# A change to a kernel

A Trainium2 kernel in Tile. Each change is traced through the code before it is run; then its result is given, and at the end why.

## The inputs

The reference program's inputs, by name, type and shape:

~~~text
L0_attn_x: float32 [4, 1024, 256]
L0_attn_w_qkv: float32 [768, 256]
L0_attn_w_proj: float32 [256, 256]
L0_attn_b_proj: float32 [256]
L0_attn_q_gamma: float32 [16]
L0_attn_q_beta: float32 [16]
L0_attn_k_gamma: float32 [16]
L0_attn_k_beta: float32 [16]
L0_ffn_w_gate: int32 [768, 256]
L0_ffn_w_up: int32 [768, 256]
L0_ffn_w_down: int32 [256, 768]
L1_attn_w_qkv: float32 [256, 768]
L1_attn_w_out: float32 [256, 256]
L1_attn_head_scales: float32 [8]
L1_ffn_norm_weight: float32 [256]
L1_ffn_router_weight: float32 [16, 256]
L1_ffn_router_bias: float32 [16]
L1_ffn_fc1_weight: float32 [12, 1024, 256]
L1_ffn_fc1_bias: float32 [12, 1024]
L1_ffn_fc2_weight: float32 [12, 256, 1024]
L1_ffn_fc2_bias: float32 [12, 256]
L1_ffn_constant_vectors: float32 [2, 256]
~~~

## The kernel

This version passes the check below. Parts that the changes do not touch are left out, as marked.

~~~python
from contextlib import ExitStack
import numpy as np
import concourse.bass as bass
import concourse.tile as tile
from concourse import mybir
from concourse._compat import with_exitstack
from concourse.masks import make_identity
F32 = mybir.dt.float32
BF16 = mybir.dt.bfloat16
I32 = mybir.dt.int32
AF = mybir.ActivationFunctionType
ALU = mybir.AluOpType
# ... lines 13 to 15 left out
P = 128
B, S, C = 4, 1024, 256
N = B * S
NT = N // P
# ... lines 20 to 24 left out
ECH = CAP // P
# ... lines 26 to 29 left out
def postln_layers_kernel(ctx: ExitStack, tc: tile.TileContext, a: dict, out: bass.AP):
# ... lines 31 to 56 left out
    before = const.tile([P, P], F32, name="before")
# ... lines 58 to 67 left out
    tok_i = const.tile([P, NT], I32, name="tok_i")
    nc.gpsimd.iota(tok_i, pattern=[[P, NT]], base=0, channel_multiplier=1)
    none_f = const.tile([P, 2, NT], F32, name="none_f")
# ... lines 71 to 82 left out
    def inv_std(work, var, n, name, rs=None):
        if rs is None:
            rs = work.tile([P, n], F32, tag="rstd", bufs=4, name=f"rs_{name}")
        nc.gpsimd.tensor_scalar(rs, var, 1e-5, None, ALU.add)
        nc.gpsimd.tensor_tensor(rs, rs, neg_half.to_broadcast([P, n]), ALU.pow)
        return rs
    def normalise(x, mean, rs):
        nc.vector.tensor_scalar(x, x, mean, rs, ALU.subtract, ALU.mult)
    with ExitStack() as main:
# ... lines 92 to 110 left out
        def flush():
            while due:
# ... lines 113 to 321 left out
        class Maxima:
# ... lines 323 to 359 left out
            def rotate(self, n=None):
                while n is None or n > 0:
# ... lines 362 to 407 left out
                    self.av = ps_av.tile([P, 512], F32, tag="av", name=f"av0_{self.b}_{self.g}_{qb}")
# ... lines 409 to 443 left out
        def add_residual(b, t, ps, name):
            if t % 2 == 0:
                mvs[b] = act.tile([P, 2, 2], F32, tag="mv", bufs=4, name=f"mv_{name}_{b}_{t}")
            x, mv = xs[b, t], mvs[b]
# ... lines 448 to 450 left out
            nc.vector.bn_aggr(mv[:, t % 2], st)
            if t % 2:
                key = (b, t // 2)
                def root():
                    rs = inv_std(act, mv[:, :, 1], 2, f"{name}_{b}_{t}")
                    if name == "a1":
# ... lines 457 to 459 left out
                        nc.gpsimd.tensor_tensor(rr, rs, rs, ALU.mult)
                        nc.gpsimd.tensor_tensor(rr, rr, mv[:, :, 1], ALU.mult)
                        inv_std(act, rr, 2, f"rms_{b}_{t}", rr)
                    def rows():
                        for i in range(2):
                            normalise(xs[b, t - 1 + i], mv[:, i, 0:1], rs[:, i : i + 1])
# ... lines 466 to 514 left out
        def ffn0(b):
# ... lines 516 to 518 left out
            def gate_up(j, f, big):
# ... lines 520 to 522 left out
                for i, w in enumerate((wg, wu)):
# ... lines 524 to 583 left out
        def dispatch(b, big, part=None):
# ... lines 585 to 597 left out
            def choose(k):
                assert (b, (first + n) // 2 - 1) in routed
                lg = logits()
                if k == 0:
                    t = late_tile(b, [P, 2, ROW], F32, "xn", 10, f"oh_{name}").rearrange("p i d -> p (i d)")
                    for i, key in enumerate((("oh", 0), ("oh", 1), "both", "cum")):
# ... lines 604 to 627 left out
                nc.vector.tensor_scalar(v["at"], ei, float(CAP), float(NSLOT), ALU.mult, ALU.add)
                nc.vector.tensor_tensor(v["at"], v["at"], none, ALU.subtract)
# ... lines 630 to 638 left out
            def slots():
                pk, keep, w = v["pk"], v["keep"], v["w"]
                none = none_f[:, :, rows]
                for k, scr in enumerate((logits(), v["cum"])):
# ... lines 643 to 647 left out
                nc.vector.tensor_tensor(pk, pk, v["at"], ALU.add)
# ... lines 649 to 660 left out
            def shares():
                v["we"] = we = act.tile([P, n, 3], F32, tag="v_we", bufs=3, name=f"we_{name}")
                wo = v["oh", 1][:, :, 1:4]
                for k, t in enumerate((we, wo)):
# ... lines 665 to 721 left out
        must = mybir.DependencyInfo(mybir.DependencyClass.Sync, mybir.DependencyReason.DATA)
        def load_rows(e, dm):
            n = ECH if e else 1
            for c in range(0, ECH, n):
# ... lines 726 to 805 left out
        class Attend1:
# ... lines 807 to 842 left out
            def values(self, i):
# ... lines 844 to 847 left out
                        ps_av.tile([P, 512], F32, tag="av", name=f"av1_{self.b}_{self.g}_{qb}"),
                        ps_m.tile([P, 512], F32, tag="m", name=f"dn1_{self.b}_{self.g}_{qb}"),
                    )
                for k, av in enumerate(self.av):
# ... lines 852 to 876 left out
        def first_units(b):
            oq0[b] = act.tile([P, TB, C], F32, tag="oq", bufs=2, name=f"oq0_{b}")
            last = None
            for g in range(G0):
# ... lines 881 to 883 left out
                for i in range(16):
                    for hp in range(2):
                        then = []
                        for j in range(2):
                            if mx is not None:
                                then += [at.head(i, 2 * hp + j), mx.head(i, 2 * (1 - hp) + j)]
                            elif hp == 0:
# ... lines 891 to 893 left out
                        if hp == 0:
                            if i > 0:
                                at.values(i - 1)
                            elif last is not None:
                                last.values(15)
                            if i == 3:
                                groups[n].turn(0, 1, name="a")
                            if i == 5 and last is not None:
                                last.unload(1)
# ... lines 903 to 918 left out
                last = at
            last.values(15)
            def end(big):
                last.unload(1, big)
            ends[b] = end
        def second_units(b):
# ... lines 925 to 932 left out
            last, to_turn = None, []
            for n in many:
# ... lines 935 to 948 left out
                if last is not None:
                    at[last[0]].values(last[1])
                last = sc
                for g, h in turns:
                    mx[g].turn(h)
                while todo:
# ... lines 955 to 957 left out
            at[last[0]].values(last[1])
        def weave(units, n, pieces, big, mid=(), at=0, side=(), side_at=0, rate=1):
            mid, side = list(mid), list(side)
            done, total = 0, len(pieces) + len(mid)
            for u, _ in enumerate(units):
# ... lines 963 to 971 left out
                while left and (done < total * (u + 1) // n):
# ... lines 973 to 980 left out
        def straight(pieces):
            for k, piece in enumerate(pieces):
# ... lines 983 to 1052 left out
        def empty_slots(e):
            if e < 0:
                empty["z"] = z = act.tile([P, ECH, ROW], F32, tag="hT", bufs=1, name="empty")
                nc.gpsimd.memset(z, 0.0)
                none = act.tile([P, ECH], I32, tag="v_none", bufs=1, name="none")
                nc.gpsimd.iota(none, pattern=[[P, ECH]], base=N, channel_multiplier=1)
                nc.gpsimd.tensor_copy(z[:, :, ROW - 1].bitcast(I32), none)
            elif e < EM:
# ... lines 1061 to 1070 left out
        for k, i in enumerate((0, 2, 4, 6, 1, 3, 5, 7, *range(8, 16))):
# ... lines 1072 to 1150 left out
        weave(second_units(2), 29, first_end(3) + ffn0(3), True)
        out2, (tu2, lo2) = out_project1(2), route(2)
        proj, out3, (tu, lo) = project1(3), out_project1(3), route(3)
        straight(proj[:4] + out2[:1] + proj[4:8] + out2[1:2])
        steps2, rows2, ends2, sends2, sums2 = dispatch(2, True)
        steps3, rows3, ends3, sends3, sums3 = dispatch(3, True, 0)
        plan = [
            [out2[2], proj[8]],
            [out2[3], proj[9]],
            [proj[10], proj[11]],
            [proj[12], tu2[0]],
            [proj[13], proj[14]],
            [proj[15], lo2[0]],
            [tu2[1]],
            [lo2[1]],
            [tu2[2]],
            [lo2[2]],
            [tu2[3]],
            [lo2[3]],
        ]
        plan = [[lambda p=p: p(True) for p in ps] for ps in plan] + [[] for _ in range(17)]
        plan[12] += steps2[:1]
        plan[13] += steps2[1:2]
        plan[14] += steps2[2:3] + steps2[4:5]
        plan[15] += steps2[3:4] + steps2[5:6] + rows2[:1]
        plan[16] += steps2[6:7] + rows2[1:3]
        plan[17] += steps2[7:8] + ends2 + sums2[:1] + rows2[3:4]
        plan[18] += rows2[4:6]
        plan[19] += rows2[6:8]
        for u, step in enumerate(sends2):
            plan[18 + u].append(step)
        for u, step in enumerate(sums2[1:]):
            plan[20 + u // 3].append(step)
        for u, p in ((16, out3[0]), (17, out3[1]), (19, tu[0]), (20, lo[0]), (20, tu[1]), (21, lo[1])):
            plan[u].append(lambda p=p: p(True))
        plan[22] += steps3[:1]
        plan[23] += steps3[1:2]
        plan[24] += steps3[2:3] + steps3[4:5]
        plan[25] += steps3[3:4] + steps3[5:6] + rows3[:1]
        plan[26] += steps3[6:7] + rows3[1:3]
        plan[27] += steps3[7:8] + ends3 + sums3[:1] + rows3[3:]
        plan[28] += sends3[:1]
        for u, _ in enumerate(second_units(3)):
            tick()
            for fn in plan[u]:
                fn()
        for _ in range(3):
            tick()
        out3[2](True)
        tick()
        out3[3](True)
        tick()
        tu[2](True)
        tick()
        lo[2](True)
        tu[3](True)
        lo[3](True)
        assert not due
        steps, rows, ends_, sends, sums = dispatch(3, True, 1)
        for step in sends3[1:] + steps[:5] + rows[:1] + steps[5:] + ends_ + rows[1:] + sends:
            step()
        nc.scalar.activation(spacer2, ones[:, 0:1], AF.Gelu)
        dm0 = tail.tile([P, ECH, ROW], F32, name="dm0")
        load_rows(0, dm0)
        for step in sums3[1:] + sums:
            step()
    ps_big = ctx.enter_context(tc.tile_pool(name="ps_ph", bufs=2, space=PSUM))
    ps_av = ctx.enter_context(tc.tile_pool(name="ps_py", bufs=2, space=PSUM))
    ps_m = ctx.enter_context(tc.tile_pool(name="ps_pt", bufs=2, space=PSUM))
    mo = ctx.enter_context(tc.tile_pool(name="mo", bufs=1))
    GRP = 4
    stored, normed = [], []
    def load_result(t0):
        x = mo.tile([P, GRP, C], F32, tag="xo", bufs=NT // GRP, name=f"xo_{t0}")
        ins = nc.sync.dma_start(x, acc_rows[:, t0 : t0 + GRP, :])
        for other in added[EM - 2]:
            tc.add_manual_dep(ins.ins, other.name, must, reason="the experts' rows")
        return x
    def moments(x, mv, name):
        st = mo.tile([P, 6], F32, tag="bnst", bufs=4, name=f"st_o_{name}")
        nc.vector.bn_stats(st, x)
        nc.vector.bn_aggr(mv, st)
    def statistics(x, t0):
        mv = mo.tile([P, GRP, 2], F32, tag="mvo", bufs=4, name=f"mvo_{t0}")
        for t in range(GRP):
            moments(x[:, t], mv[:, t], t0 + t)
        rs = inv_std(mo, mv[:, :, 1], GRP, f"o_{t0}")
        sh = mo.tile([P, GRP], F32, tag="sho", bufs=4, name=f"sho_{t0}")
        nc.gpsimd.tensor_scalar(sh, mv[:, :, 0], -1.0, None, ALU.mult)
        nc.gpsimd.tensor_tensor(sh, sh, rs, ALU.mult)
        normed.append((x, mv, rs, sh, t0))
    def finish():
        x, mv, rs, sh, t0 = normed.pop(0)
        for t in range(GRP):
            if t == GRP - 1:
                normalise(x[:, t], mv[:, t, 0:1], rs[:, t : t + 1])
            else:
                nc.scalar.activation(x[:, t], x[:, t], AF.Identity, bias=sh[:, t : t + 1], scale=rs[:, t : t + 1])
        to = out[t0 * P : (t0 + GRP) * P, :].rearrange("(t p) d -> p t d", p=P)
        stored.append(nc.sync.dma_start(to, x).ins)
    def fill_empty(e, dm):
        one = mo.tile([P, ROW], F32, tag="one", bufs=1, name=f"one_{e}")
        ins = nc.sync.dma_start(one, disp_d[e * CAP, :].partition_broadcast(P))
        for other in sent:
            tc.add_manual_dep(ins.ins, other.name, must, reason="rows of all tokens")
        to, gap, away = [mo.tile([P, ECH], F32, tag=n, bufs=1, name=f"{n}_{e}") for n in ("to", "gap", "away")]
        first = mo.tile([P, 1], F32, tag="first", bufs=1, name=f"first_{e}")
        to_i = mo.tile([P, ECH], I32, tag="to_i", bufs=2, name=f"to_i_{e}")
        nc.vector.tensor_copy(first, one[:, C + 3 : C + 4].bitcast(I32))
        nc.vector.tensor_scalar(first, first, float(N - 1), None, ALU.min)
        nc.vector.tensor_copy(to, dm[:, :, C + 3].bitcast(I32))
        nc.vector.tensor_scalar(gap, to, float(N), None, ALU.is_ge)
        for c in range(ECH):
            nc.vector.scalar_tensor_tensor(
                dm[:, c, : C + 3], one[:, : C + 3], gap[:, c : c + 1], dm[:, c, : C + 3], ALU.mult, ALU.add
            )
        nc.vector.tensor_scalar(away, to, first, -1.0, ALU.subtract, ALU.mult)
        nc.vector.tensor_tensor(away, away, gap, ALU.mult)
        nc.vector.tensor_tensor(to_i, to, away, ALU.add)
        return to_i
    added = [[]]
    rows, dmTs, ws = {0: dm0}, {}, {}
    def turn_rows(e):
        dm = rows[e]
        pool, tag = (mo, dict(tag="dmT", bufs=2)) if e else (tail, {})
        dmTs[e] = dmT = pool.tile([P, 2, CAP], F32, name=f"dmT_{e}", **tag)
        ws[e] = w = mo.tile([P, ECH], F32, tag="w", bufs=2, name=f"w_{e}")
        nc.vector.scalar_tensor_tensor(w, dm[:, :, C], float(e - EM), dm[:, :, C + 1], ALU.is_equal, ALU.mult)
        nc.vector.tensor_tensor(w, w, dm[:, :, C + 2], ALU.add)
        for c in range(2):
            transpose_to(
                dmT[:, c, :].rearrange("p (n q) -> p n q", n=ECH),
                lambda i: dm[:, i, c * P : (c + 1) * P],
                ps_m,
                f"ptd_{e}_{c}",
                nc.scalar.copy,
            )
    placed = []
    def place(e, c):
        nc.gpsimd.memset(spacer, 0.0)
        ins = nc.gpsimd.indirect_dma_start(
            out=out,
            out_offset=bass.IndirectOffsetOnAxis(ap=to_is[e][:, c : c + 1], axis=0),
            in_=xls[e][:, c, :],
            in_offset=None,
        )
        for other in stored + placed[-1:]:
            tc.add_manual_dep(ins.ins, other.name, must, reason="the rows' last form")
        placed.append(ins.ins)
    to_is, xls = {}, {}
    turn_rows(0)
    for e in range(EM):
        last = e == EM - 1
        near = e >= EM - 2
        f1, f2 = loaded[e]
        dm, dmT = rows[e], dmTs[e]
        hT = mo.tile([P, FF1 // P, CAP], F32, tag="hTm", bufs=2, name=f"hTm_{e}")
        if near:
            xls[e] = mo.tile([P, ECH, C], F32, tag="xl", bufs=2, name=f"xl_{e}")
            for c in range(ECH):
                ins = nc.gpsimd.indirect_dma_start(
                    out=xls[e][:, c, :],
                    out_offset=None,
                    in_=acc_d,
                    in_offset=bass.IndirectOffsetOnAxis(ap=to_is[e][:, c : c + 1], axis=0),
# ... lines 1316 to 1321 stand in the diff
            ph = ps_big.tile([P, S], F32, tag="big", name=f"ph_{e}_{f}")
            for i in range(2):
                for c in range(2):
                    nc.tensor.matmul(
                        ph[:, i * CAP : (i + 1) * CAP],
                        f1[:, c, (f + i) * P : (f + i + 1) * P],
                        dmT[:, c, :],
                        start=c == 0,
                        stop=c == 1,
                    )
            for i in range(2):
                nc.scalar.activation(
                    hT[:, f + i, :], ph[:, i * CAP : (i + 1) * CAP], AF.Gelu, bias=b1[:, e, f + i : f + i + 1]
                )
            if f == 0 and not last:
                if 0 < e:
                    loaded.append(load_expert(e + 1, nc.scalar))
                rows[e + 1] = mo.tile([P, ECH, ROW], F32, tag="dm", bufs=2, name=f"dm_{e + 1}")
                load_rows(e + 1, rows[e + 1])
# ... lines 1341 to 1351 stand in the diff
            if c == ECH - 1 and not last:
                turn_rows(e + 1)
            py = ps_av.tile([P, 512], F32, tag="av", name=f"py_{e}_{c}")
            for f in range(FF1 // P):
                nc.tensor.matmul(py[:, :C], hT[:, f, c * P : (c + 1) * P], f2[:, f, :], start=f == 0, stop=f == FF1 // P - 1)
            w = ws[e][:, c : c + 1]
            nc.vector.tensor_tensor(yo[:, c, :], py[:, :C], b2[:, e, :], ALU.add)
            if not last:
                nc.vector.tensor_scalar_mul(yo[:, c, :], yo[:, c, :], w)
                nc.gpsimd.memset(spacer, 0.0)
                ins = nc.gpsimd.indirect_dma_start(
                    out=acc_d,
                    out_offset=bass.IndirectOffsetOnAxis(ap=dm[:, c, C + 3 : C + 4].bitcast(I32), axis=0),
                    in_=yo[:, c, :],
                    in_offset=None,
                    compute_op=ALU.add,
                )
                for other in added[e + 1]:
                    tc.declare_no_dep(ins.ins, other, reason="different rows")
                for other in added[e] if e else based:
                    tc.add_manual_dep(ins.ins, other.name, must, reason="the same rows")
                added[e + 1].append(ins.ins)
            if near:
                x = xls[e][:, c, :]
                if last:
                    nc.vector.scalar_tensor_tensor(x, yo[:, c, :], w, x, ALU.mult, ALU.add)
                else:
                    nc.vector.tensor_tensor(x, yo[:, c, :], x, ALU.add)
                mv = mo.tile([P, 2], F32, tag="mvl", bufs=2, name=f"mvl_{e}_{c}")
                moments(x, mv, f"{e}_{c}")
                rs = inv_std(mo, mv[:, 1:2], 1, f"l_{e}_{c}")
# ... lines 1383 to 1391 stand in the diff
    x = np.asarray(i["L0_attn_x"]).reshape(N, C)
    half = D0 // 2
    inv_freq = f(1.0) / np.power(f(10000.0), np.arange(half, dtype=f) / f(half))
    ang = np.outer(np.arange(S, dtype=f), inv_freq).astype(f)
    cos, sin = np.cos(ang).astype(f), np.sin(ang).astype(f)
    dirs = np.array([[(h >> 2 & 1) * 2 - 1, (h >> 1 & 1) * 2 - 1, (h & 1) * 2 - 1] for h in range(H1)], f)
    dirs = (dirs / np.sqrt(f(3.0))).astype(f)
    w1 = np.asarray(i["L1_attn_w_qkv"])
    w0 = np.asarray(i["L0_attn_w_qkv"]).T
    w0 = np.concatenate([w0[:, k : k + C // 2] for k in (0, C, C // 2, C + C // 2)] + [w0[:, 2 * C :]], 1)
    arrays = {
        "x": x,
        "xT": x.T,
        "w0qkv": w0,
        "w0p": np.asarray(i["L0_attn_w_proj"]).T,
        "b0p": np.asarray(i["L0_attn_b_proj"]),
        "gamma": np.concatenate([np.asarray(i["L0_attn_q_gamma"]), np.asarray(i["L0_attn_k_gamma"])]),
        "beta": np.concatenate([np.asarray(i["L0_attn_q_beta"]), np.asarray(i["L0_attn_k_beta"])]),
        "cos": np.concatenate([cos, cos], 1),
        "sin": np.concatenate([-sin, sin], 1),
        "wg": np.asarray(i["L0_ffn_w_gate"]).T,
        "wu": np.asarray(i["L0_ffn_w_up"]).T,
        "wd": np.asarray(i["L0_ffn_w_down"]).T,
        "w1q": w1[:, :C],
        "w1k": w1[:, C : 2 * C],
        "w1v": w1[:, 2 * C :],
        "w1o": np.asarray(i["L1_attn_w_out"]),
        "hs": np.asarray(i["L1_attn_head_scales"]),
        "dirs": dirs.reshape(-1),
        "nw": np.asarray(i["L1_ffn_norm_weight"]),
        "nwc": np.asarray(i["L1_ffn_norm_weight"]).reshape(2, P).T,
        "wr": np.asarray(i["L1_ffn_router_weight"]).T,
        "rb": np.asarray(i["L1_ffn_router_bias"]),
        "fc1": np.asarray(i["L1_ffn_fc1_weight"]).transpose(0, 2, 1),
        "b1": np.asarray(i["L1_ffn_fc1_bias"]).reshape(EM, FF1 // P, P).transpose(2, 0, 1).reshape(P, -1),
        "fc2": np.asarray(i["L1_ffn_fc2_weight"]).transpose(0, 2, 1),
        "b2": np.asarray(i["L1_ffn_fc2_bias"]).reshape(-1),
        "cv": np.asarray(i["L1_ffn_constant_vectors"]).reshape(-1),
    }
    return {k: np.ascontiguousarray(v) for k, v in arrays.items()}
def kernel(**inputs):
    import concourse.bacc as bacc
    from concourse.bass_utils import run_bass_kernel_spmd
    nc = bacc.Bacc("TRN2", target_bir_lowering=False, num_devices=1)
    arrays = _arrays(inputs)
    aps = {
        k: nc.dram_tensor(f"in_{k}", v.shape, mybir.dt.from_np(v.dtype), kind="ExternalInput").ap()
        for k, v in arrays.items()
    }
    out = nc.dram_tensor("out_0", (N, C), F32, kind="ExternalOutput").ap()
    with tile.TileContext(nc) as tc:
        postln_layers_kernel(tc, aps, out)
    r = run_bass_kernel_spmd(nc, [{f"in_{k}": v for k, v in arrays.items()}], core_ids=[0])
    return r.results[0]["out_0"].reshape(B, S, C)
~~~

## The check

Each version is built for the chip and then run in the instruction-level simulator with its race detector on. The run must end, and the outputs must be finite and agree with the reference within bounds. A version can fail by a data race, a semaphore race, a deadlock, NaN or inf, wrong values, a read of memory that it has not written, or a refusal by the build. The simulator fills memory that was never written with NaN and refuses most reads of bytes that still belong to an earlier tile. Tile gives a tile its slot at its first write; tiles of one tag take their slots in the order in which the code first writes them, while other ready work may be reordered; a deadlock over slots is found when the kernel is built.

## Change 1, to the kernel above

~~~diff
--- before.py
+++ after.py
@@ -1316,6 +1316,9 @@
                 )
                 for other in added[e]:
                     tc.add_manual_dep(ins.ins, other.name, must, reason="the same rows")
+        if last:
+            for c in range(ECH):
+                place(e - 1, c)
         if near and not last:
             xo = [load_result(t0) for t0 in range(0, NT, GRP)]
         for f in range(0, FF1 // P, 2):
@@ -1341,11 +1344,10 @@
         if e >= EM - 3 and not last:
             to_is[e + 1] = fill_empty(e + 1, rows[e + 1])
         if near and not last:
-            for k, x in enumerate(xo):
-                statistics(x, k * GRP)
+            for k in range(5):
+                statistics(xo[k], k * GRP)
                 if k:
                     finish()
-            finish()
         yo = mo.tile([P, ECH, C], F32, tag="yo", bufs=2, name=f"yo_{e}")
         added.append([])
         for c in range(ECH):
@@ -1383,9 +1385,10 @@
                 normalise(x, mv[:, 0:1], rs)
                 if last:
                     place(e, c)
-        if near and not last:
-            for c in range(ECH):
-                place(e, c)
+                elif c < 3:
+                    statistics(xo[5 + c], (5 + c) * GRP)
+        while normed:
+            finish()
     ordered.close()
 def _arrays(i):
     f = np.float32
~~~

### Trace

1. The diff, hunk by hunk.
 - Hunk 1: at the head of the last expert's iteration, after its gather of `xls[e]`, it adds `place(e - 1, c)` for each c in `range(ECH)`. This touches `out` in DRAM, `to_is[e-1]`, `xls[e-1]`, `spacer` and `placed`.
 - Hunk 2: at e = EM-2, `statistics` runs for xo[0..4] only, with `finish` after k = 1..4, and the trailing `finish()` goes. Tags mvo, rstd, sho and bnst are touched.
 - Hunk 3: the place loop at the end of e = EM-2 goes. Inside the c loop, non-last, c < 3 calls `statistics(xo[5 + c], ...)`, and after the loop `while normed: finish()` runs.

2. Are all eight groups covered? NT = 4096/128 = 32 and GRP = 4, so xo has 8 entries, t0 = 0, 4, ..., 28. Hunk 2 handles k = 0..4, hunk 3 handles 5, 6, 7, provided c reaches 2. ECH = CAP // P has its CAP line left out. `ph` is [P, S] with S = 1024 and holds `i * CAP : (i + 1) * CAP` for i < 2, in two-bank tiles; CAP = 512 fits one bank per matmul and gives ECH = 4. `transpose_to` with n=ECH into a ps_m tile of 512 columns fits as well. With ECH = 4, c = 0, 1, 2 run, so groups 5, 6, 7 are done.

3. Where does the `elif` attach? The context is `if last: place(e, c)` under `if near:`, after `normalise(x, mv[:, 0:1], rs)`. The `elif c < 3` therefore runs only for e = EM-2, where `xo` was assigned by `if near and not last`. The name holds.

4. `normed` by hand: k=0 appends (1). k=1 appends (2), finish leaves 1. The same for k=2, 3, 4, leaving group 4 pending. Then c = 0, 1, 2 append 5, 6, 7, giving four pending; `while normed` drains groups 4, 5, 6, 7. In total eight finishes, eight `stored` entries. At other e, `normed` is empty and the loop is idle.

5. Slots: can four pending groups deadlock? mvo and sho have bufs=4: groups 4..7 hold exactly four slots, and groups 0..3 were released by their finishes, which precede in code. Tag rstd is shared in pool mo at bufs=4: `inv_std(mo, ...)` is called by `statistics` and by `inv_std(mo, mv[:, 1:2], 1, f"l_{e}_{c}")`.
 Order of first writes after group 4: l_0, o_20, l_1, o_24, l_2, o_28, l_3. Group 4's rs (o_16) is live until its finish after the c loop. Sequence: o_16, l_0, o_20, l_1 take four slots; l_0 frees when `normalise` for c=0 ends. o_24 takes l_0's slot. l_2 needs a slot: live are o_16, o_20, o_24, and l_1, released after its normalise. l_2 takes l_1's slot. Then o_28 needs l_2's slot after its normalise: live o_16, o_20, o_24, o_28 all wait for `finish`.

6. l_3 at c = 3: `rs = inv_std(mo, mv[:, 1:2], 1, ...)` is first written before any finish of groups 4 to 7 in code. All four rstd slots are held by o_16, o_20, o_24, o_28, whose last readers are the activations and `normalise` in `finish()`, issued in code after the c loop. Does the scheduler escape by running finish first? The finish for group 4 reads o_16, already written, on ScalarE with `sh` and on VectorE by `normalise`. These do not depend on l_3's values.
 On VectorE and GpSimd, other ready work may be reordered, so the finishes may be taken ahead while l_3's first write waits for a slot. The slot order binds only first writes of one tag; finish writes no new tile, and its operands are ready. So the release of o_16 needs activations (t = 0..2), a normalise (t = 3), and nothing behind l_3. No cycle arises on this account.

7. Do the other readers of that blocked work matter? `normalise(x, ..., rs)` for c=3 waits for l_3; yo and mvl tiles are unaffected. mvl has bufs=2: c = 3 takes c = 1's slot, free. bnst at 4 is short lived. The finishes lie on independent tiles xo (bufs 8).

8. Order of DRAM writes: `place(e - 1, c)` waits on `stored + placed[-1:]`, and by the last iteration `stored` holds all eight. Both sets of rows are written after their whole-row stores, and place(EM-1) chains through `placed[-1]`. `to_is` has bufs=2, `xl` bufs=2: EM-2's and EM-1's tiles coexist.

9. Does the last gather from `acc_d` or the moved scatter conflict? place writes `out`, not `acc_d`. The load of xo waits on `added[EM - 2]`; at e = EM-2 that list holds expert EM-3's adds, while expert EM-2's adds to `acc_d` must follow those reads. Tile's tracking of the xo reads against the indirect writes is unaltered by the diff, and the loads stand before the adds still. `spacer` memsets repeat the existing pattern on GpSimd.

10. Weighing: the riskiest point is the rstd tag at four slots with o_16 to o_28 live when l_3 is written. It closes because `finish()` needs nothing from l_3 and may be scheduled past it. Space is unchanged, operands are as before. The forecast is a pass, with a remaining risk of a slot deadlock if the blocked first write holds back the finishes.

Verdict before the run: it passes the check (chance of passing: 62 in 100).

### Result

The version deadlocked.

~~~text
DeadlockException: Deadlock detected!
Tile rs_l_10_3_19717 (needed by I-19718, InstTensorScalarPtr from kernel.py::86) is waiting for a slot of tag 'rstd' of pool 'mo' (bufs=4); all of that tag's slots are held by rs_o_16_19540, rs_o_20_19589, rs_o_24_19632, rs_o_28_19675.
Tile py_11_2_19846 (needed by I-19847, InstMatmult from kernel.py::1358) is waiting for a slot of tag 'av' of pool 'ps_py' (bufs=2); all of that tag's slots are held by py_11_0_19800, py_11_1_19823.
If the tiles on a line above must be live at the same time, raise bufs= for their tag or give some of them another tag.
  line 1445, in kernel: with tile.TileContext(nc) as tc:
~~~

## Trying a fix

Step 6 tallied this: `rs_l_10_3` needs a fifth `rstd` slot while `rs_o_16`, `20`, `24`, `28` hold all four (bufs=4). Its escape failed: their finishes follow in `while normed`. `py_11_2` waits downstream, behind `py_11_0` and `py_11_1`. A finish must precede `l_10_3`; one per group needs no space.

~~~diff
--- before.py
+++ after.py
@@ -1388,4 +1388,5 @@
                 elif c < 3:
                     statistics(xo[5 + c], (5 + c) * GRP)
+                    finish()
         while normed:
             finish()
~~~

Each c below 3 now finishes group 4 + c, so only `o_28` of the groups is pending at `l_10_3`, and `while normed` drains it. At most three `rstd` tiles must be live among four slots; `mvo` and `sho` need two. All eight stores still precede the moved `place` calls. No space is added. The remaining risk is a race the deadlock hid around those scatters, which keep their explicit dependencies. Chance of passing: 85 in 100.

The patched version passed the check.

The pass confirms that one `finish()` per group removes the deadlock; the patched version was not run on a chip. This cures the fault. It gives up part of the change: groups 4 to 6 finish inside the c loop, and only group 7 is left to `while normed`. "A finish must precede `l_10_3`" is too strong: by the count a fifth slot, a separate tag, or taking the statistics of group 7 after `l_10_3` would also leave room.

## Why change 1 failed

The rule comes from the code and the message: tiles kept live across a later first write of their tag, because their last readers are held behind it, must, together with the tile being written, fit its bufs. The message names the holders of the slots, not what holds the late finishes back. That is likely VectorE order: the `normalise` in `finish`, for the last t of a group, stands behind the one that needs the blocked tile. Before the change, the finishes in the loop and the trailing `finish()` drained every group ahead of the c loop.

On a chip. The build stops while the instructions are being ordered, so no program exists and nothing reaches a chip.

The trace in hindsight. Step 5 counted correctly: "live o_16, o_20, o_24, o_28 all wait for `finish`". Step 6 then went wrong with "the finishes may be taken ahead while l_3's first write waits for a slot" and "No cycle arises on this account". It assumed, without checking, that code standing after a blocked first write will be scheduled before it. The printed order was enough to raise the alarm: `inv_std(mo, mv[:, 1:2], 1, ...)` for c = 3, then a VectorE `normalise` on its result, and only then `while normed: finish()`.

Step 7 looked at that `normalise` but not at what comes behind it on VectorE. Step 10 repeated the unsupported closure, although it named the right risk. The counts of steps 2, 4 and 5 hold for the version as changed; in the patched version at most two groups are pending at once.

To carry over. When a change delays the last readers of tiles past later first writes of the same tag, count the live tiles at each such write in code order, the new tile included, and do not rely on the scheduler to run the releasing code early once the count exceeds bufs.
